# A change to a kernel

A Trainium2 kernel in Tile. Each change is traced through the code before it is run; then its result is given, and at the end why.

## The inputs

From the reference program:

~~~python
kernel_name = 'mk_seq_preln_d2_jaxref_r8_d3afc8'
~~~

The reference program's inputs, by name, type and shape:

~~~text
L0_attn_x: float32 [8, 512, 128]
L0_attn_wq: float32 [128, 16, 64]
L0_attn_bq: float32 [16, 64]
L0_attn_wk: float32 [128, 16, 64]
L0_attn_bk: float32 [16, 64]
L0_attn_wv: float32 [128, 16, 64]
L0_attn_bv: float32 [16, 64]
L0_attn_wo: float32 [16, 64, 128]
L0_attn_bo: float32 [128]
L0_ffn_w_gate: float32 [352, 128]
L0_ffn_w_up: float32 [352, 128]
L0_ffn_w_down: float32 [128, 352]
L1_attn_Wq: float32 [128, 16, 8]
L1_attn_Wk: float32 [128, 16, 8]
L1_attn_Wv: float32 [128, 16, 8]
L1_attn_Wout: float32 [16, 8, 128]
L1_ffn_norm_w: float32 [128]
L1_ffn_w1: float32 [512, 128]
L1_ffn_w3: float32 [512, 128]
L1_ffn_w2: float32 [128, 512]
L1_ffn_gate_w: float32 [8, 128]
L1_ffn_a1: float32 [8, 16, 128]
L1_ffn_b1: float32 [8, 512, 16]
L1_ffn_a3: float32 [8, 16, 128]
L1_ffn_b3: float32 [8, 512, 16]
L1_ffn_a2: float32 [8, 16, 512]
L1_ffn_b2: float32 [8, 128, 16]
~~~

## The kernel

This version passes the check below. Parts that the changes do not touch are left out, as marked.

~~~python
from contextlib import ExitStack
import concourse.bass as bass
import concourse.tile as tile
from concourse import mybir
from concourse._compat import with_exitstack
from concourse.bass import ts
from concourse.masks import make_identity
F32 = mybir.dt.float32
F32R = mybir.dt.float32r
BF16 = mybir.dt.bfloat16
U32 = mybir.dt.uint32
AF = mybir.ActivationFunctionType
ALU = mybir.AluOpType
AX = mybir.AxisListType
P = 128
NB = 8
S = 512
NT = S // P
D = 128
HD0 = 1024
NC0 = HD0 // P
FF = 352
FP = 384
NF0 = FP // P
H1 = 16
NG = 4
E = 8
R = 16
FM = 512
NFM = FM // P
VW = 10
NEG = -1.0e30
class View:
    def __init__(self, buf, shape, path=()):
        self.buf, self.shape, self.path = buf, tuple(shape), path
    def _new(self, shape, *step):
        return View(self.buf, shape, (*self.path, step))
    def __getitem__(self, key):
        keys = key if isinstance(key, tuple) else (key,)
        shape, at = [], 0
        for k in keys:
            n = self.shape[at]
            if isinstance(k, slice):
                shape.append(len(range(*k.indices(n))))
            elif not isinstance(k, int):
                shape.append(k.size)
            at += 1
        return self._new((*shape, *self.shape[at:]), "__getitem__", (key,), {})
    def rearrange(self, pattern, **sizes):
        left, right = pattern.split("->")
        asked, at = dict(sizes), 0
        for group in _groups(left):
            n, free = self.shape[at], []
            for name in group:
                if name in sizes:
                    n //= sizes[name]
                else:
                    free.append(name)
            for name in free:
                sizes[name] = n
            at += 1
        shape = []
        for group in _groups(right):
            n = 1
            for name in group:
                n *= sizes[name]
            shape.append(n)
        return self._new(shape, "rearrange", (pattern,), asked)
    def unsqueeze(self, d):
        return self._new((*self.shape[:d], 1, *self.shape[d:]), "unsqueeze", (d,), {})
    def to_broadcast(self, shape):
        return self._new(shape, "to_broadcast", (list(shape),), {})
    def bitcast(self, dtype):
        return self._new(self.shape, "bitcast", (dtype,), {})
    def real(self):
        v = self.buf.place
        for name, a, k in self.path:
            v = getattr(v, name)(*a, **k)
        return v
# ... lines 80 to 93 left out
    def __init__(self, tag=None, place=None):
        self.tag, self.place = tag, place
        self.writer, self.readers = None, []
        self.first, self.users = None, {}
class Step:
    def __init__(self, number, engine, lane):
        self.number, self.engine, self.rank, self.lane = number, engine, 0.0, lane
        self.calls, self.needs, self.takes, self.uses = [], {}, [], {}
        self.cost, self.slow, self.port = 0.0, 0.0, False
        self.start = self.end = None
TWO_PORTS = ("tensor_tensor", "scalar_tensor_tensor", "tensor_scalar")
class Plan:
    HOP = {"tensor": 0.1, "gpsimd": 0.1, "vector": 0.1, "scalar": 0.1, "sync": 0.2}
    def __init__(self, nc):
        self.nc, self.steps, self.open = nc, [], None
        self.lane, self.tags, self.psum = None, {}, ()
        self.engines = {n: Engine(self, n) for n in (*self.HOP, "either")}
    def tag(self, name, places):
        self.tags[name] = list(places)
    def tile(self, tag, shape):
        buf = Buf(tag)
        place = self.tags[tag][0]
        v = View(buf, place.shape)
        whole = list(place.shape[1:])
        n, have = 1, 1
        for s in shape[1:]:
            n *= s
        for s in whole:
            have *= s
        if list(shape[1:]) != whole:
            if len(whole) > 1:
                names = " ".join(f"a{i}" for i in range(len(whole)))
                v = v.rearrange(f"p {names} -> p ({names})")
            if n != have:
                v = v[:, 0:n]
            if len(shape) > 2:
                names = [f"b{i}" for i in range(len(shape) - 1)]
                v = v.rearrange(
                    f"p ({' '.join(names)}) -> p {' '.join(names)}", **dict(zip(names, shape[1:]))
                )
        return v[0 : shape[0]] if shape[0] != P else v
    def fixed(self, place):
        return View(Buf(place=place), place.shape)
    def one_go(self):
        return OneGo(self)
    def together(self):
        return Together(self)
    def span(self, lane, low, high):
        return Span(self, lane, low, high)
    def add(self, engine, method, a, k):
        step = self.open
        if step is None:
# ... lines 146 to 162 left out
        elif engine in ("vector", "either") and method in TWO_PORTS and _free(out[0]) >= 64:
# ... lines 164 to 170 left out
    def reads(self, step, buf):
        assert buf.writer is not None or buf.tag is None
        if buf.writer is not None and buf.writer is not step:
            step.needs[buf.writer] = True
        buf.readers.append(step)
        self.used(step, buf)
    def writes(self, step, buf):
        for s in (buf.writer, *buf.readers):
            if s is not None and s is not step:
                step.needs[s] = True
        buf.writer, buf.readers = step, []
        if buf.first is None and buf.tag is not None:
            buf.first = step
            step.takes.append(buf)
        self.used(step, buf)
    def used(self, step, buf):
        buf.users[step] = True
        step.uses[buf] = True
    def ordered(self):
        free = {tag: list(range(len(places))) for tag, places in self.tags.items()}
        slots = {}
        left = {s: len(s.needs) for s in self.steps}
        then = {s: [] for s in self.steps}
        for s in self.steps:
# ... lines 195 to 197 left out
        for s in self.steps:
            for b in s.uses:
                users[b] = len(b.users)
        ready_at = {s: 0.0 for s in self.steps}
        waiting = {e: [] for e in self.engines}
# ... lines 203 to 205 left out
        turns = {}
        for s in sorted(self.steps, key=lambda s: (s.rank, s.number), reverse=True):
            for b in s.takes:
                turns.setdefault((s.lane, b.tag), []).append(b)
        busy = dict.fromkeys(self.engines, 0.0)
        port = 0.0
        ends = []
        now, done, order, stuck = 0.0, 0, [], False
        while done < len(self.steps):
            for e in self.HOP:
                while busy[e] <= now:
                    best, kept = None, set()
                    shared = waiting["either"] if e in ("vector", "gpsimd") else []
                    ready = [s for s in (*waiting[e], *shared) if ready_at[s] <= now]
                    for s in sorted(ready, key=lambda s: (s.rank, s.number)):
                        if s.port and port > now:
# ... lines 222 to 225 left out
                        if not all(
                            all(b in turns[s.lane, t][-len(bs) :] for b in bs)
                            for t, bs in asked.items()
                        ):
                            continue
                        if all(
                            (t not in kept or stuck) and len(free[t]) >= len(bs) for t, bs in asked.items()
                        ):
                            best = s
                            break
                        kept.update(asked)
                    if best is None:
                        break
                    s, stuck = best, False
                    waiting[s.engine].remove(s)
                    if s.engine == "either":
                        s.engine = e
                        s.cost = s.slow if e == "gpsimd" else s.cost
                    for b in s.takes:
                        slots[b] = free[b.tag].pop(0)
                        turns[s.lane, b.tag].remove(b)
                    s.start, s.end = now, now + s.cost + (2.0 if e == "sync" else 0.0)
                    busy[e] = now + s.cost
                    if s.port:
# ... lines 250 to 253 left out
                    for n in then[s]:
                        left[n] -= 1
                        hop = self.HOP[e] if n.engine != e or e == "sync" else 0.0
                        ready_at[n] = max(ready_at[n], s.end + hop)
                        if not left[n]:
                            waiting[n.engine].append(n)
            times = [t for t, _, _ in ends if t > now]
            times += [busy[e] for e in self.HOP if busy[e] > now]
            times += [port] if port > now else []
            times += [ready_at[s] for w in waiting.values() for s in w if ready_at[s] > now]
            if done < len(self.steps):
                assert times or not stuck, "no step can go on"
                stuck = not times
# ... lines 267 to 279 left out
    def issue(self):
        for s in self.ordered():
            for b in s.takes:
                b.place = self.tags[b.tag][self.slots[b]]
            e = getattr(self.nc, s.engine)
            for method, a, k in s.calls:
                if method is None:
                    continue
                a = [x.real() if isinstance(x, View) else x for x in a]
                k = {n: x.real() if isinstance(x, View) else x for n, x in k.items()}
                getattr(e, method)(*a, **k)
class OneGo:
    def __init__(self, plan):
        self.plan = plan
    def __enter__(self):
        p = self.plan
        assert p.open is None
        p.open = Step(len(p.steps), None, p.lane)
        p.steps.append(p.open)
    def __exit__(self, *_):
        self.plan.open = None
class Together:
    def __init__(self, plan):
        self.plan = plan
    def __enter__(self):
        self.first = len(self.plan.steps)
    def __exit__(self, *_):
        some = self.plan.steps[self.first :]
        for s in some[1:]:
            for n in s.needs:
                if n not in some:
                    some[0].needs[n] = True
class Span:
    def __init__(self, plan, lane, low, high):
        self.plan, self.lane, self.low, self.high = plan, lane, low, high
    def __enter__(self):
        self.plan.lane = self.lane
        self.first = len(self.plan.steps)
    def __exit__(self, *_):
        steps = self.plan.steps[self.first :]
        total, done = sum(s.cost for s in steps) or 1.0, 0.0
        for s in steps:
            s.rank = self.low + (self.high - self.low) * done / total
            done += s.cost
class Nc:
    def __init__(self, plan):
        for name, engine in plan.engines.items():
            setattr(self, name, engine)
class Engine:
    def __init__(self, plan, name):
        self.plan, self.name = plan, name
    def __getattr__(self, method):
        return lambda *a, **k: self.plan.add(self.name, method, a, k)
LAG = 1.0
DENSE = 1.1
def _free(v):
    n = 1
    for s in v.shape[1:]:
        n *= s
    return n
def cost(engine, method, out, ins, a, k):
    n = _free(out)
    wide = max([n] + [_free(v) for v in ins])
    if engine == "tensor":
        if method == "transpose":
            return 0.12
        lhs, rhs = (list(a) + [k.get("lhsT"), k.get("rhs")])[1:3]
        rows, cols, n = lhs.shape[0], _free(lhs), _free(rhs)
        if BF16 in (getattr(lhs, "dtype", None), getattr(rhs, "dtype", None)):
            return 0.08
        if rows == 32:
            return 0.055 + n * 0.125e-3
        if rows <= 64:
            return 0.09 + n * 0.25e-3
        if n < 16:
            return 0.2
        if cols < 64:
            return 0.035 + n * 0.42e-3
        return DENSE * (0.04 + n * 1.66e-3)
    if engine == "vector":
        if method == "reciprocal":
            return 0.06 + n * 6.3e-3
        if method == "tensor_scalar":
            return 0.14 + n * 0.57e-3
        if method == "bn_stats":
            return 0.21
        return 0.12 + wide * 1.05e-3
    if engine == "scalar":
        at_each = [k.get(w) for w in ("bias", "scale")]
        return 0.13 + wide * 0.79e-3 + sum(
            t for v, t in zip(at_each, (0.05, 0.1)) if v is not None and not isinstance(v, float)
        )
    if engine == "gpsimd":
        if method == "affine_select":
            return 0.42
        if method == "memset":
            return 0.12
        if k.get("op") == ALU.pow or ALU.pow in a:
            return 1.15
        return 0.1 + n * 2.3e-3
    return 0.62
LANES = ("linear", "fp4", "attention", "routing")
SBUF = (
    ("x", [P, NT, D], 6, F32),
    *((f"st {lane}", [P, NT, 6], 1, F32) for lane in LANES),
    *((f"mv {lane}", [P, NT, 2], 2, F32) for lane in LANES),
    *((f"s4 {lane}", [P, NT], 10, F32) for lane in LANES),
    ("s1", [P, 1], 8, F32),
    ("xn", [P, NT, D], 1, F32),
    ("xnT", [P, S], 1, F32),
    ("kf", [P, S], 2, F32),
    ("qf", [P, S], 7, F32),
    ("z", [P, S], 3, F32),
    ("r", [P, S], 1, F32),
    ("y", [P, S], 2, F32),
    ("wk_o", [P, D], 5, F32),
    ("xf", [P, NT, D], 2, F32),
    ("xfT", [P, S], 1, F32),
    ("sc", [P, 44], 4, F32),
    ("qa", [P, 704], 2, F32),
    ("h", [P, 2, FF], 2, F32),
    ("hq", [P, 2, FP], 2, F32),
    ("hqT", [P, NF0, P], 2, F32),
    ("xa", [P, NT, D], 1, F32),
    ("xr", [P, NT, D], 1, F32),
    ("xaT", [P, S], 1, F32),
    ("qk", [P, 2, S], 2, F32R),
    ("on", [P, NT, D], 1, F32),
    ("oT", [P, NT, P], 2, F32),
    ("mx", [P, 4, NT], 2, F32),
    ("m2", [P, 4, 2, NT], 2, F32R),
    ("mr", [32, P], 2, F32R),
    ("rz", [P, NT * 4], 2, F32),
    ("pr", [P, 2, S], 4, F32),
    ("tT", [P, S], 1, F32),
    ("pb", [P, NT, E], 1, F32),
    ("mk", [P, 2, S], 1, BF16),
    ("top", [P, 2, NT], 1, F32),
    ("oh", [P, NT, E], 2, F32),
    ("ohr", [P, NT, E, R], 1, BF16),
# ... lines 420 to 455 left out
):
    dev = tc.nc
    plan = Plan(dev)
    PSUM = bass.MemoryType.PSUM
    const = ctx.enter_context(tc.tile_pool(name="const", bufs=1))
    sums = ctx.enter_context(tc.tile_pool(name="sums", bufs=1, space=PSUM))
    def places(name, shape, count, dtype=F32, pool=None):
        plan.tag(name, [
            (pool or const).tile(list(shape), dtype, name=f"{name}_{i}", tag=f"{name}_{i}")
            for i in range(count)
        ])
    plan.psum = ("pair", "mid", "ahead")
    places("pair", [P, 2, 512], 2, pool=sums)
    places("mid", [P, 512], 1, pool=sums)
    places("ahead", [P, 512], 3, pool=sums)
    dev.vector.memset(plan.tags["mid"][0], 0.0)
    for name, shape, count, dtype in SBUF:
        places(name, shape, count, dtype)
    def load(name, src, queue=dev.sync):
        t = const.tile(list(src.shape), F32, name=name, tag=name)
        queue.dma_start(t, src)
        return t
    def load_x(b):
        t = plan.tile("x", [P, NT, D])
        if b == 0:
            plan.add("sync", None, (t,), {})
        else:
            plan.engines["sync"].dma_start(t, x[b].rearrange("(t p) d -> p t d", p=P))
        return t
    dev.sync.dma_start(plan.tags["x"][0], x[0].rearrange("(t p) d -> p t d", p=P))
    bqkv_sb = load("bqkv_sb", bqkv)
    wk_sb = load("wk_sb", wk)
    wv_sb = load("wv_sb", wv)
    wq_sb = load("wq_sb", wq)
    wo_sb = load("wo_sb", wo.rearrange("(c p) o -> p c o", p=P), dev.scalar)
    bo_sb = load("bo_sb", bo.rearrange("(o i) -> o i", i=1), dev.scalar)
    wst = plan.tags["um"][0].rearrange("p a b s -> p (a b s)")[:, 0 : 3 * NF0 * D].rearrange(
        "p (i c d) -> p i c d", i=3, c=NF0
    )
    dev.gpsimd.memset(wst[:, 0:2, 2, :], 0.0)
    dev.gpsimd.memset(wst[:, 2, 2, :], 0.0)
    for i, w in enumerate((w_gate, w_up)):
        dev.sync.dma_start(wst[:, i, 0:2, :], w[0:256].rearrange("(c p) d -> p c d", p=P))
        dev.sync.dma_start(wst[0:96, i, 2, :], w[256:FF])
    dev.sync.dma_start(wst[:, 2].rearrange("p c d -> p (c d)")[:, 0:FF], w_down)
    wide = plan.tags["act"][0].rearrange("p i (h c) -> p i h c", c=32)
    for i, w in enumerate((aq, ak)):
        dev.sync.dma_start(wide[:, i], w.rearrange("d (h c) -> d h c", c=32))
    aqk_sb = const.tile([P, 2, H1, 8], F32, name="aqk_sb", tag="aqk_sb")
    dev.gpsimd.tensor_copy(aqk_sb, wide[:, :, :, 0:8])
    aq_sb, ak_sb = (aqk_sb[:, i].rearrange("p h c -> p (h c)") for i in range(2))
    av_sb = load("av_sb", av)
    aout_sb = load("aout_sb", aout)
    one_row_sb = load("one_row_sb", one_row)
    nw_sb = load("nw_sb", norm_w)
    gw_sb = load("gw_sb", gwt)
    w1_sb = load("w1_sb", w1t)
    w3_sb = load("w3_sb", w3t)
    w2_sb = load("w2_sb", w2t.rearrange("(c p) d -> p c d", p=P))
    a1_sb = load("a1_sb", a1t)
    a3_sb = load("a3_sb", a3t)
    a2_sb = load("a2_sb", a2t.rearrange("(c p) e -> p c e", p=P))
    b1_sb = load("b1_sb", b1)
    b3_sb = load("b3_sb", b3)
    b2_sb = load("b2_sb", b2)
    ident = const.tile([P, P], F32, name="ident", tag="ident")
    make_identity(dev, ident)
    ident16 = const.tile([P, P], BF16, name="ident16", tag="ident16")
    dev.vector.tensor_copy(ident16, ident)
    mask_q = const.tile([P, P], BF16, name="mask_q", tag="mask_q")
    dev.gpsimd.memset(mask_q, 0.0)
    dev.gpsimd.affine_select(
        out=mask_q, in_=mask_q, pattern=[[-1, P]], compare_op=ALU.is_ge,
        fill=NEG, base=0, channel_multiplier=1,
    )
    neghalf = const.tile([P, NT], F32, name="neghalf", tag="neghalf")
    dev.gpsimd.memset(neghalf, -0.5)
    rank = const.tile([P, NT, E], F32, name="rank", tag="rank")
    for e in range(E):
        dev.gpsimd.memset(rank[:, :, e : e + 1], float(E - e))
    eps_sb = const.tile([P, 1], F32, name="eps_sb", tag="eps_sb")
    dev.gpsimd.memset(eps_sb, 1e-6)
    one_sb = const.tile([P, 1], F32, name="one_sb", tag="one_sb")
    dev.gpsimd.memset(one_sb, 1.0)
    vas = [const.tile([P, NT, H1, VW], F32, name=f"va{i}", tag=f"va{i}") for i in range(2)]
    for t in vas:
        dev.gpsimd.memset(t, 0.0)
        dev.gpsimd.memset(t[:, :, :, 8:9], 1.0)
    NKT = 4
    kTs = [const.tile([P, S], F32R, name=f"kT{i}", tag=f"kT{i}") for i in range(NKT)]
    qTs = [const.tile([P, S], F32R, name=f"qT{i}", tag=f"qT{i}") for i in range(NKT)]
    for some, value in ((kTs, 1.0), (qTs[1::2], 0.0)):
        for t in some:
            dev.vector.tensor_scalar(t, wq_sb[:, 0:S], 0.0, value, ALU.mult, ALU.add)
    wT = const.tile([P, 3, NF0, P], F32, name="wT", tag="wT")
    nc = Nc(plan)
    vas = [plan.fixed(t) for t in vas]
    kTs = [plan.fixed(t) for t in kTs]
    qTs = [plan.fixed(t) for t in qTs]
    wT = plan.fixed(wT)
    memory = ctx.enter_context(tc.tile_pool(name="memory", bufs=1, space=bass.MemoryType.DRAM))
    stacks = [
        plan.fixed(memory.tile([2, 4, P, S], F32, name=f"stacks{i}", tag=f"stacks{i}"))
        for i in range(2)
    ]
    wst = plan.fixed(wst)
    one_go, together, new = plan.one_go, plan.together, plan.tile
    xs = {}
    def rsqrt_plus(src, eps):
        t = new(f"s4 {plan.lane}", [P, NT])
        nc.vector.tensor_scalar(t, src, eps, None, ALU.add)
        o = new(f"s4 {plan.lane}", [P, NT])
        nc.gpsimd.tensor_tensor(o, t, neghalf, ALU.pow)
        return o
    def ln_stats(xt):
        st = new(f"st {plan.lane}", [P, NT, 6])
        mv = new(f"mv {plan.lane}", [P, NT, 2])
        for t in range(NT):
            nc.vector.bn_stats(st[:, t, :], xt[:, t, :])
        for t in range(NT):
            nc.vector.bn_aggr(mv[:, t, :], st[:, t, :])
        return mv, rsqrt_plus(mv[:, :, 1], 1e-5)
    def ln_apply(dst, xt, mv, rstd):
        off = new(f"s4 {plan.lane}", [P, NT])
        nc.vector.scalar_tensor_tensor(off, mv[:, :, 0], -1.0, rstd, ALU.mult, ALU.mult)
        for t in range(NT):
            nc.scalar.activation(
                dst[:, t, :], xt[:, t, :], AF.Identity,
                bias=off[:, t : t + 1], scale=rstd[:, t : t + 1],
            )
    def transposed(src, n, tag):
        pt = new(tag, [P, 512])
        with one_go():
            for t in range(n):
                nc.tensor.transpose(pt[:, ts(t, P)], src[:, t, :], ident)
        return pt[:, 0 : n * P]
    def normed_T(xt, tag, xn_tag, xnT_tag):
        xn = new(xn_tag, [P, NT, D])
        ln_apply(xn, xt, *ln_stats(xt))
        xnT = new(xnT_tag, [P, S])
        nc.scalar.copy(xnT, transposed(xn, NT, tag))
        return xnT
    def swish(dst, gate, up):
        nc.scalar.activation(dst, gate, AF.Tanh, scale=0.5)
        nc.vector.scalar_tensor_tensor(dst, dst, 1.0, gate, ALU.add, ALU.mult)
        nc.vector.scalar_tensor_tensor(dst, dst, 0.5, up, ALU.mult, ALU.mult)
    def linear_attention(b):
        xnT = normed_T(xs[b], "ahead", "xn", "xnT")
        def elu(c, i, w, tag, **accum):
            pw = new("ahead", [P, S])
            nc.tensor.matmul(pw, w[:, ts(c, P)], xnT, start=True, stop=True)
            f = new(tag, [P, S])
            bias = bqkv_sb[:, i, c : c + 1]
            nc.scalar.activation(f, pw, AF.Relu, bias=bias)
            nc.scalar.activation(pw, pw, AF.Exp, bias=bias)
            nc.vector.scalar_tensor_tensor(f, pw, -1.0, f, ALU.add, ALU.min, **accum)
            return f
        def features(c):
            ks, kv = new("s1", [P, 1]), new("s1", [P, 1])
            kf = elu(c, 1, wk_sb, "kf", accum_out=ks)
            nc.vector.tensor_scalar(ks, ks, float(S), None, ALU.add)
            pw = new("ahead", [P, S])
            nc.tensor.matmul(pw, wv_sb[:, ts(c, P)], xnT, start=True, stop=True)
            nc.vector.scalar_tensor_tensor(pw, kf, 1.0, pw, ALU.add, ALU.mult, accum_out=kv)
            nc.vector.scalar_tensor_tensor(
                kv, ks, bqkv_sb[:, 2, c : c + 1], kv, ALU.mult, ALU.add
            )
            qf = elu(c, 0, wq_sb, "qf")
            nc.scalar.activation(qf, qf, AF.Identity, bias=one_sb)
            z = new("z", [P, S])
            nc.scalar.activation(z, qf, AF.Identity, bias=eps_sb, scale=ks)
            wk_o = new("wk_o", [P, D])
            nc.scalar.activation(wk_o, wo_sb[:, c, :], AF.Copy, scale=kv)
            return qf, z, wk_o
        def products(c):
            (q0, z0, w0), (q1, z1, w1) = features(c), features(c + 1)
            r = new("r", [P, S])
            nc.either.tensor_tensor(r, z0, z1, ALU.mult)
            nc.either.tensor_tensor(q0, q0, z1, ALU.mult)
            nc.either.tensor_tensor(q1, q1, z0, ALU.mult)
            for part in (slice(0, 256), slice(256, S)):
                nc.vector.reciprocal(r[:, part], r[:, part])
            nc.either.tensor_tensor(q0, q0, r, ALU.mult)
            nc.either.tensor_tensor(q1, q1, r, ALU.mult)
            return [(w0, q0), (w1, q1)]
        return [p for c in range(0, NC0, 2) for p in products(c)]
    def linear_out(b, pairs):
        y = new("y", [P, S])
        for half in range(2):
            po = new("ahead", [P, S])
            with together():
                for i, (wk_o, qz) in enumerate(pairs[4 * half : 4 * half + 4]):
                    nc.tensor.matmul(po, wk_o, qz, start=(i == 0), stop=(i == 3))
            if half == 0:
                nc.scalar.activation(y, po, AF.Identity, bias=bo_sb)
            else:
                nc.vector.tensor_tensor(y, po, y, ALU.add)
        g = new("y", [P, S])
        nc.scalar.activation(g, y, AF.Square)
        nc.vector.tensor_scalar(g, g, 0.044715, 1.0, ALU.mult, ALU.add)
        nc.either.tensor_tensor(g, g, y, ALU.mult)
        nc.scalar.activation(g, g, AF.Tanh, scale=0.7978845608028654)
        nc.vector.scalar_tensor_tensor(g, g, 1.0, y, ALU.add, ALU.mult)
        pt = transposed(g.rearrange("p (t d) -> p t d", t=NT), NT, "ahead")
        xf = xs[b].rearrange("p t d -> p (t d)")
        nc.vector.scalar_tensor_tensor(xf, pt, 0.5, xf, ALU.mult, ALU.add)
    def quantised(dst, src):
        rows = dst.shape[1]
        n = src.shape[1]
        nb = n // 16
# ... lines 666 to 669 left out
        m = new("qa", [P, n])
        nc.vector.tensor_reduce(sc, src3, AX.X, ALU.max, apply_absolute_value=True)
        nc.vector.tensor_scalar(sc, sc, 1.0 / 6.0, 1e-12, ALU.mult, ALU.max)
        nc.vector.reciprocal(rs, sc)
        nc.vector.tensor_scalar(rs, rs, 1.0 - 2.0 ** -24, None, ALU.mult)
        nc.either.tensor_tensor(
            a.rearrange("p (k i) -> p k i", i=16), src3,
            rs.unsqueeze(2).to_broadcast([P, nb, 16]), ALU.mult,
        )
        nc.vector.tensor_scalar(
            m.bitcast(U32), a.bitcast(U32), 0x7F800000, None, ALU.bitwise_and
        )
        nc.vector.tensor_scalar(m, m, 1.0, 1.5 * 2.0 ** 22, ALU.max, ALU.mult)
        nc.either.tensor_tensor(a, a, m, ALU.add)
        nc.either.tensor_tensor(a, a, m, ALU.subtract)
        nc.either.tensor_tensor(
            dst, a.rearrange("p (a k i) -> p a k i", a=rows, i=16),
            sc.rearrange("p (a k) -> p a k", a=rows).unsqueeze(3).to_broadcast(
                [P, rows, nb // rows, 16]
            ),
            ALU.mult,
        )
    def fp4_weights():
        for i in range(3):
            wqt = new("hq", [P, NF0, D])
            quantised(
                wqt.rearrange("p (w c) (k i) -> p w (c k) i", w=1, i=16),
                wst[:, i].rearrange("p c d -> p (c d)"),
            )
            nc.scalar.copy(
                wT[:, i].rearrange("p c m -> p (c m)"), transposed(wqt, NF0, "ahead")
            )
    def fp4_feed_forward(b):
# ... lines 703 to 710 left out
        for half in range(2):
            h = new("h", [P, 2, FF])
            for j in range(2):
                t = 2 * half + j
                pg2 = new("pair", [P, 2, 512])
                pgu = [pg2[:, i, 0:FF] for i in range(2)]
                with one_go():
                    for i in range(2):
                        nc.tensor.matmul(
                            pgu[i], xqT[:, ts(t, P)],
                            wT[:, i].rearrange("p c m -> p (c m)")[:, 0:FF],
                            start=True, stop=True,
                        )
                swish(h[:, j, :], *pgu)
            hq = new("hq", [P, 2, FP])
            nc.gpsimd.memset(hq[:, :, FF:FP], 0.0)
            quantised(
                hq[:, :, 0:FF].rearrange("p t (k i) -> p t k i", i=16),
# ... lines 729 to 731 left out
            for j in range(2):
                hqT = new("hqT", [P, NF0, P])
                nc.scalar.copy(
                    hqT.rearrange("p c m -> p (c m)"),
                    transposed(
                        hq[:, j, :].rearrange("p (c m) -> p c m", c=NF0), NF0, "ahead"
                    ),
                )
                hqTs.append(hqT)
            pd = new("ahead", [P, 2, D])
            with together():
                for j in range(2):
                    for c in range(NF0):
                        nc.tensor.matmul(
                            pd[:, j, :], hqTs[j][:, c, :], wT[:, 2, c, :],
                            start=(c == 0), stop=(c == NF0 - 1),
                        )
            some = xs[b][:, 2 * half : 2 * half + 2, :]
            nc.vector.tensor_tensor(some, pd, some, ALU.add)
    def projected(b):
        xnT = normed_T(xs[b], "ahead", "xa", "xaT")
        pqk = new("pair", [P, 2, S])
        nc.tensor.matmul(pqk[:, 0, :], aq_sb, xnT, start=True, stop=True)
        nc.tensor.matmul(pqk[:, 1, :], ak_sb, xnT, start=True, stop=True)
        upper, lower = new("qk", [P, 2, S]), new("qk", [P, 2, S])
        nc.scalar.copy(upper, pqk)
        nc.vector.tensor_tensor(lower, pqk, upper.bitcast(F32), ALU.subtract)
        pv = new("ahead", [P, S])
        with one_go():
            for t in range(NT):
                nc.tensor.matmul(
                    pv[:, ts(t, P)], xnT[:, ts(t, P)], av_sb, start=True, stop=True
                )
        nc.scalar.copy(
            vas[b % 2].rearrange("p t h c -> p (t h) c")[:, :, 0:8],
            pv.rearrange("p (k c) -> p k c", c=8),
        )
        for c in range(4):
            with one_go():
                for which, half in enumerate((c // 2, c % 2)):
                    nc.sync.dma_start(
                        stacks[b % 2][which, c], (upper, lower)[half].bitcast(F32)[:, which, :]
                    )
    def duo(ts_, n, i):
        return ts_[(2 * n + i) % NKT]
    def stack(i, h):
        return slice(64 * h + 32 * i, 64 * h + 32 * i + 32)
    def spread(n):
        rows = 32 * (n % NG)
        for i in range(2):
            with one_go():
                for h in range(2):
                    mine = slice(rows + 16 * i + 8 * h, rows + 16 * i + 8 * h + 8)
                    for which, dst in enumerate((qTs, kTs)):
                        nc.sync.dma_start(
                            duo(dst, n, i).bitcast(F32)[stack(i, h), :],
                            stacks[n // NG % 2][which, :, mine, :],
                        )
    def largest(n, t, mx):
        w = (t + 1) * P
        pscs = [new("pair", [P, 2, 512]) for _ in range(2)]
        with one_go():
            for i, psc in enumerate(pscs):
                for h in range(2):
                    rows = stack(i, h)
                    nc.tensor.matmul(
                        psc[:, h, 0:w], duo(qTs, n, i)[rows, ts(t, P)],
                        duo(kTs, n, i)[rows, 0:w], start=True, stop=False,
                    )
            for psc in pscs:
                for h in range(2):
                    nc.tensor.matmul(
                        psc[:, h, ts(t, P)], ident16, mask_q, start=False, stop=True
                    )
        for i, psc in enumerate(pscs):
            nc.vector.tensor_reduce(
                mx[:, 2 * i : 2 * i + 2, t], psc[:, :, 0:w], AX.X, ALU.max, negate=True
            )
    def to_queries(n, mx):
        m2 = new("m2", [P, 4, 2, NT])
        nc.vector.tensor_copy(m2[:, :, 0, :], mx)
        nc.vector.tensor_tensor(m2[:, :, 1, :], mx, m2.bitcast(F32)[:, :, 0, :], ALU.subtract)
        pt = new("ahead", [P, S])
        nc.tensor.transpose(
            pt[0:32, 0:P], m2.bitcast(F32).rearrange("p j k t -> p (j k t)"), ident
        )
        mr = new("mr", [32, P])
        nc.scalar.copy(mr, pt[0:32, 0:P])
        with one_go():
            for j in range(4):
                i, h = j // 2, j % 2
                row = 64 * h + 32 * (1 - i)
                nc.sync.dma_start(
                    duo(qTs, n, i).bitcast(F32)[row : row + 2, :],
                    mr.bitcast(F32)[8 * j : 8 * j + 8, :],
                )
    def scores(n, t, i):
        w = S - t * P
        psc = new("pair", [P, 2, 512])
        with one_go():
            for h in range(2):
                rows = slice(64 * h, 64 * h + (64 if i else 34))
                nc.tensor.matmul(
                    psc[:, h, 0:w], duo(kTs, n, i)[rows, ts(t, P)],
                    duo(qTs, n, i)[rows, t * P : S], start=True, stop=True,
                )
        pr = new("pr", [P, 2, S])
        nc.scalar.activation(pr[:, :, 0:w], psc[:, :, 0:w], AF.Exp, scale=8.0 ** -0.5)
        nc.gpsimd.affine_select(
            out=pr[:, :, 0:P], in_=pr[:, :, 0:P], pattern=[[0, 2], [1, P]],
            compare_op=ALU.is_ge, fill=0.0, base=0, channel_multiplier=-1,
        )
        return pr
    def group(n, on):
        b, g = n // NG, n % NG
        more = n + 1 < NG * NB
        if more:
            begin(n + 1)
            mx = new("mx", [P, 4, NT])
        po = new("mid", [P, S])
        for t in range(NT):
            if more:
                largest(n + 1, t, mx)
            prs = [scores(n, t, i) for i in range(2)]
            with one_go():
                for j in range(4):
                    nc.tensor.matmul(
                        po[32 * j : 32 * j + VW, t * P : S], vas[b % 2][:, t, 4 * g + j, :],
                        prs[j // 2][:, j % 2, 0 : S - t * P],
                        start=(t == 0), stop=(t == NT - 1),
                    )
        if more:
            to_queries(n + 1, mx)
        oT = new("oT", [P, NT, P])
        nc.scalar.copy(oT.rearrange("p t q -> p (t q)"), po)
        pt = transposed(oT, NT, "ahead").rearrange("p (k c) -> p k c", c=32)
        rz = new("rz", [P, NT * 4])
        nc.vector.reciprocal(rz, pt[:, :, 8])
        nc.vector.tensor_tensor(
            on.rearrange("p t (h c) -> p t h c", c=8)[:, :, 4 * g : 4 * g + 4, :],
            pt.rearrange("p (t j) c -> p t j c", t=NT)[:, :, :, 0:8],
            rz.rearrange("p (t j) -> p t j", t=NT).unsqueeze(3).to_broadcast([P, NT, 4, 8]),
            ALU.mult,
        )
    def to_model(b, on):
        onT = new("oT", [P, NT, P]).rearrange("p t q -> p (t q)")
        nc.scalar.copy(onT, transposed(on, NT, "ahead"))
        pa = new("ahead", [P, NT, D])
        with one_go():
            for t in range(NT):
                nc.tensor.matmul(
                    pa[:, t, :], onT[:, ts(t, P)], aout_sb, start=True, stop=True
                )
        nc.vector.tensor_tensor(xs[b], pa, xs[b], ALU.add)
    def begin(n):
        if n % NG == 0:
            projected(n // NG)
        spread(n)
    def causal_attention(b):
        on = new("on", [P, NT, D])
        for n in range(NG * b, NG * b + NG):
            group(n, on)
        to_model(b, on)
    def first_maxima():
        begin(0)
        mx = new("mx", [P, 4, NT])
        for t in range(NT):
            largest(0, t, mx)
        to_queries(0, mx)
    given = {}
    def routed(b):
        mv, rstd = ln_stats(xs[b])
        ms = new(f"s4 {plan.lane}", [P, NT])
        nc.vector.tensor_tensor(ms, rstd, rstd, ALU.mult)
# ... lines 906 to 910 left out
        tT = new("tT", [P, S])
        nc.scalar.activation(tT, transposed(nx, NT, "ahead"), AF.Copy, scale=nw_sb)
        pg = new("ahead", [P, NT, E])
        with one_go():
            for t in range(NT):
                nc.tensor.matmul(pg[:, t, :], tT[:, ts(t, P)], gw_sb, start=True, stop=True)
        def per_expert(v):
            return v.unsqueeze(2).to_broadcast([P, NT, E])
        def reduced(src, op):
            o = new(f"s4 {plan.lane}", [P, NT])
            nc.vector.tensor_reduce(o, src, AX.X, op)
            return o
        pb = new("pb", [P, NT, E])
        nc.vector.tensor_tensor(pb, pg, per_expert(reduced(pg, ALU.max)), ALU.subtract)
        nc.scalar.activation(pb, pb, AF.Exp)
        gs = reduced(pb, ALU.add)
        nc.vector.reciprocal(gs, gs)
        nc.vector.tensor_tensor(pb, pb, per_expert(gs), ALU.mult)
        mk = new("mk", [P, 2, S])
        top = new("top", [P, 2, NT])
        for k in range(2):
            nc.vector.tensor_reduce(top[:, k, :], pb, AX.X, ALU.max)
            oh = new("oh", [P, NT, E])
            nc.vector.tensor_tensor(oh, pb, per_expert(top[:, k, :]), ALU.is_equal)
            nc.vector.tensor_tensor(oh, oh, rank, ALU.mult)
            nc.vector.tensor_tensor(oh, oh, per_expert(reduced(oh, ALU.max)), ALU.is_equal)
            if k == 0:
                nc.vector.scalar_tensor_tensor(pb, oh, -2.0, pb, ALU.mult, ALU.add)
            ohr = new("ohr", [P, NT, E, R])
            nc.vector.tensor_copy(ohr, oh.unsqueeze(3).to_broadcast([P, NT, E, R]))
            pm = new("ahead", [P, S])
            with one_go():
                for t in range(NT):
                    nc.tensor.matmul(
                        pm[:, ts(t, P)], ohr[:, t].rearrange("p e r -> p (e r)"), ident16,
                        start=True, stop=True,
                    )
            nc.scalar.copy(mk[:, k, :], pm)
        ws = new(f"s4 {plan.lane}", [P, NT])
        nc.vector.tensor_tensor(ws, top[:, 0, :], top[:, 1, :], ALU.add)
        nc.vector.reciprocal(ws, ws)
        nc.vector.tensor_tensor(top, top, ws.unsqueeze(1).to_broadcast([P, 2, NT]), ALU.mult)
        tw = new("tw", [P, 2, S])
        for k in range(2):
            ptw = new("ahead", [P, S])
            with one_go():
                for t in range(NT):
                    nc.tensor.transpose(
                        ptw[:, ts(t, P)], top[:, k, t : t + 1].to_broadcast([P, P]), ident
                    )
            nc.scalar.copy(tw[:, k, :], ptw)
        given[b] = (tT, mk, tw)
    def experts(b):
# ... lines 964 to 966 left out
        nc.vector.tensor_tensor(dm, mk[:, 1, :], mk[:, 0, :], ALU.subtract)
        for i, a in enumerate((a1_sb, a3_sb)):
            pu = new("ahead", [P, S])
            nc.tensor.matmul(pu, a, tT, start=True, stop=True)
            for k, m in enumerate((mk[:, 0, :], dm)):
                nc.vector.scalar_tensor_tensor(um[:, k, i, :], pu, 2.0, m, ALU.mult, ALU.mult)
        up = ((w1_sb, b1_sb), (w3_sb, b3_sb))
        acts = []
        for f in range(NFM):
            cols = ts(f, P)
            acts.append(new("act", [P, 2, S]))
            ph = [new("ahead", [P, 512]) for _ in range(2)]
            for k in range(2):
                with together():
                    for i, (w, bb) in enumerate(up):
                        if k == 0:
                            nc.tensor.matmul(ph[i], w[:, cols], tT, start=True, stop=False)
                        nc.tensor.matmul(
                            ph[i], bb[:, cols], um[:, k, i, :], start=False, stop=True,
                            skip_group_check=k == 1,
                        )
# ... lines 988 to 991 left out
        for k in range(2):
            pa = new("ahead", [P, S])
            with together():
                for f in range(NFM):
                    nc.tensor.matmul(
                        pa, a2_sb[:, f, :], acts[f][:, k, :], start=(f == 0), stop=(f == NFM - 1)
                    )
# ... lines 999 to 1001 left out
        for a in (*acts, am):
            nc.either.tensor_tensor(a[:, 0, :], a[:, 0, :], a[:, 1, :], ALU.add)
        for half in range(2):
            po = new("ahead", [P, 2, D])
            with together():
                for j in range(2):
                    cols = ts(2 * half + j, P)
                    for f in range(NFM):
                        nc.tensor.matmul(
                            po[:, j, :], acts[f][:, 0, cols], w2_sb[:, f, :],
                            start=(f == 0), stop=False,
                        )
                    nc.tensor.matmul(po[:, j, :], am[:, 0, cols], b2_sb, start=False, stop=True)
            some = xs[b][:, 2 * half : 2 * half + 2, :]
            nc.vector.tensor_tensor(some, po, some, ALU.add)
        nc.sync.dma_start(out[b].rearrange("(t p) d -> p t d", p=P), xs[b])
    def stage(lane, low, high, what, *args):
        with plan.span(lane, low, high):
            return what(*args)
# ... lines 1021 to 1040 left out
def _laid_out(v):
    import numpy as np
    v = {k: np.asarray(a) for k, a in v.items()}
    def heads(w):
        z = np.zeros((D, H1, 32), w.dtype)
        z[:, :, :8] = w
        return z.reshape(D, H1 * 32)
# ... lines 1048 to 1078 left out
def kernel(**inputs):
# ... lines 1080 to 1084 left out
    for i, a in enumerate(_laid_out(inputs)):
        a = np.ascontiguousarray(a)
        arrays[f"in_{i}"] = a
        args.append(
            nc.dram_tensor(f"in_{i}", a.shape, mybir.dt.from_np(a.dtype), kind="ExternalInput").ap()
        )
    args.append(nc.dram_tensor("out_0", (NB, S, D), F32, kind="ExternalOutput").ap())
# ... lines 1092 to 1095 left out
~~~

## The check

Each version is built for the chip and then run in the instruction-level simulator with its race detector on. The run must end, and the outputs must be finite and agree with the reference within bounds. A version can fail by a data race, a semaphore race, a deadlock, NaN or inf, wrong values, a read of memory that it has not written, or a refusal by the build. The simulator fills memory that was never written with NaN and refuses most reads of bytes that still belong to an earlier tile. Tile gives a tile its slot at its first write; tiles of one tag take their slots in the order in which the code first writes them, while other ready work may be reordered; a deadlock over slots is found when the kernel is built.

## Change 1, to the kernel above

~~~diff
--- before.py
+++ after.py
@@ -371,7 +371,7 @@
         )
     if engine == "gpsimd":
         if method == "affine_select":
-            return 0.42
+            return 0.12 + n * 1.2e-3
         if method == "memset":
             return 0.12
         if k.get("op") == ALU.pow or ALU.pow in a:
@@ -789,6 +789,34 @@
                         )
     def largest(n, t, mx):
         w = (t + 1) * P
+        if w <= 256:
+            psc = new("pair", [P, 2, 512])
+            with one_go():
+                for i in range(2):
+                    for h in range(2):
+                        rows = stack(i, h)
+                        nc.tensor.matmul(
+                            psc[:, h, w * i : w * i + w], duo(qTs, n, i)[rows, ts(t, P)],
+                            duo(kTs, n, i)[rows, 0:w], start=True, stop=False,
+                        )
+                    if i == 0:
+                        nc.tensor.matmul(
+                            psc[:, 0, ts(t, P)], ident16, mask_q, start=False, stop=True
+                        )
+                nc.tensor.matmul(
+                    psc[:, 0, w + t * P : 2 * w], ident16, mask_q, start=False, stop=True
+                )
+                both = psc[:, 1, 0 : 2 * w].rearrange("p (i k) -> p i k", i=2)
+                nc.tensor.matmul(
+                    both[:, :, ts(t, P)], ident16,
+                    mask_q.unsqueeze(1).to_broadcast([P, 2, P]), start=False, stop=True,
+                )
+            nc.vector.tensor_reduce(
+                mx[:, :, t].rearrange("p (i h) -> p h i", i=2),
+                psc[:, :, 0 : 2 * w].rearrange("p h (i k) -> p h i k", i=2),
+                AX.X, ALU.max, negate=True,
+            )
+            return
         pscs = [new("pair", [P, 2, 512]) for _ in range(2)]
         with one_go():
             for i, psc in enumerate(pscs):
@@ -825,23 +853,34 @@
                     duo(qTs, n, i).bitcast(F32)[row : row + 2, :],
                     mr.bitcast(F32)[8 * j : 8 * j + 8, :],
                 )
-    def scores(n, t, i):
+    def scores(n, t):
         w = S - t * P
-        psc = new("pair", [P, 2, 512])
-        with one_go():
-            for h in range(2):
-                rows = slice(64 * h, 64 * h + (64 if i else 34))
-                nc.tensor.matmul(
-                    psc[:, h, 0:w], duo(kTs, n, i)[rows, ts(t, P)],
-                    duo(qTs, n, i)[rows, t * P : S], start=True, stop=True,
-                )
-        pr = new("pr", [P, 2, S])
-        nc.scalar.activation(pr[:, :, 0:w], psc[:, :, 0:w], AF.Exp, scale=8.0 ** -0.5)
-        nc.gpsimd.affine_select(
-            out=pr[:, :, 0:P], in_=pr[:, :, 0:P], pattern=[[0, 2], [1, P]],
-            compare_op=ALU.is_ge, fill=0.0, base=0, channel_multiplier=-1,
-        )
-        return pr
+        heads = {}
+        for some in ((0, 1),) if w <= 256 else ((0,), (1,)):
+            k = len(some)
+            psc = new("pair", [P, 2, 512])
+            with one_go():
+                for at, i in enumerate(some):
+                    for h in range(2):
+                        rows = slice(64 * h, 64 * h + (64 if i else 34))
+                        nc.tensor.matmul(
+                            psc[:, h, w * at : w * at + w], duo(kTs, n, i)[rows, ts(t, P)],
+                            duo(qTs, n, i)[rows, t * P : S], start=True, stop=True,
+                        )
+            pr = new("pr", [P, 2, k, w])
+            nc.scalar.activation(
+                pr.rearrange("p h k w -> p h (k w)"), psc[:, :, 0 : k * w], AF.Exp,
+                scale=8.0 ** -0.5,
+            )
+            first = pr.rearrange("p h k w -> p (h k) w")[:, :, 0:P]
+            nc.gpsimd.affine_select(
+                out=first, in_=first, pattern=[[0, 2 * k], [1, P]],
+                compare_op=ALU.is_ge, fill=0.0, base=0, channel_multiplier=-1,
+            )
+            for at, i in enumerate(some):
+                for h in range(2):
+                    heads[2 * i + h] = pr[:, h, at, :]
+        return heads
     def group(n, on):
         b, g = n // NG, n % NG
         more = n + 1 < NG * NB
@@ -852,12 +891,12 @@
         for t in range(NT):
             if more:
                 largest(n + 1, t, mx)
-            prs = [scores(n, t, i) for i in range(2)]
+            prs = scores(n, t)
             with one_go():
                 for j in range(4):
                     nc.tensor.matmul(
                         po[32 * j : 32 * j + VW, t * P : S], vas[b % 2][:, t, 4 * g + j, :],
-                        prs[j // 2][:, j % 2, 0 : S - t * P],
+                        prs[j],
                         start=(t == 0), stop=(t == NT - 1),
                     )
         if more:
~~~

### Trace

1. The hunks in order.
- `cost`: `affine_select` becomes `0.12 + n * 1.2e-3`; this touches only the planner's ranks and issue order.
- `largest`: a new branch for `w <= 256` (t = 0, 1) takes one `pair` tile `[P, 2, 512]` instead of two. Bank h holds i = 0 at columns `0:w` and i = 1 at `w:2w`. Three mask matmuls and one `tensor_reduce` into `mx[:, :, t]` follow.
- `scores`: takes `(n, t)`; for `w <= 256` (t = 2, 3) one `pair` tile and one `pr` tile `[P, 2, k, w]` serve both i. It returns `heads`.
- `group`: the rhs of the `po` matmuls becomes `prs[j]`.

2. `largest`, the layout. Each `psc[:, h, :]` is 512 fp32, one 2 KiB bank. At t = 0, w = 128 and columns 0:256 are used; at t = 1, w = 256 and columns 0:512 fill the bank exactly. `stack(i, h)` gives rows 0:32 for (0,0), 64:96 for (0,1), 32:64 for (1,0) and 96:128 for (1,1). Every output spans 128 partitions.

3. Issue order inside `one_go`, at t = 1:
- M1: bank 0, 0:256, rows 0:32, `start=True, stop=False`
- M2: bank 1, 0:256, rows 64:96, `start=True, stop=False`
- M3: bank 0, 128:256, mask, `start=False, stop=True`
- M4: bank 0, 256:512, rows 32:64, `start=True`
- M5: bank 1, 256:512, rows 96:128, `start=True`
- M6: bank 0, `w + t * P : 2 * w` = 384:512, mask
- M7: bank 1, `both[:, :, ts(t, P)]` = 128:256 and 384:512, mask

At t = 0 the mask ranges are 0:128 (M3), 128:256 (M6), and 0:128 with 128:256 (M7).

4. Do the written-bits survive in bank 0? The Trainium skill, "PSUM — Partial Sum Buffer", states that a matmul with the first flag clears the bits of the whole bank on the quadrants it writes, and that a later matmul without it adds where the bit is set and overwrites where it is clear. M1 sets 0:256 and M3 adds the mask onto 128:256. M4 clears the bank and sets 256:512; the data in 0:256 stays and nothing more accumulates there. M6 adds onto 384:512. Bank 0 holds both masked score blocks.

5. The same question for bank 1. M2 sets 0:256. M5 clears the bank and sets 256:512. M7 adds on 384:512, but on 128:256 the bit is clear, so it overwrites: the diagonal block of head (i = 0, h = 1) becomes `mask_q` alone, 0 or `NEG`. At t = 0 that is the whole range 0:128, so the maximum is 0 for every query. At t = 1 it is the larger of 0 and the maximum over keys 0:128. The value in `mx[:, 1, t]` is no longer the true row maximum for queries 0:256.

6. How far does that travel? `to_queries` puts the negated maximum into spare rows of `qTs`, where `kTs` holds 1.0, so `scores` forms `exp((s - m) * 8 ** -0.5)`. Numerator and the ones column `t[:, :, :, 8:9]` carry the same factor, and `rz` divides it out. A wrong m cancels unless the exponent passes about 88, which needs s - m above about 250, or every term underflows. The input values are not printed; q and k come from a layer-normed row over 8 columns a head. This fault changes outputs only for very large scores, so it is possible, not certain.

7. Two writers in one bank: which row tiles are they? In the old branch `pscs[i][:, h]` gave four banks to the four 32-row tiles, one each. Now bank 0 takes M1 (rows 0:32) and M4 (rows 32:64); bank 1 takes M2 (rows 64:96) and M5 (rows 96:128). The same skill page says that different row tiles may not access one bank at the same time, that software must synchronise them, and that two such writes into one bank and quadrant raise the collision error. Disjoint columns do not help.

8. What separates each pair? All seven matmuls are on the TensorE queue and write one tile, and Tile gives two TensorE instructions queue order only, which does not suffice across row tiles. The Trainium skill, "TensorE: Matmul & The Clock Gate", states that matmuls start and end in program order but that those in different row groups run at once, a few nanoseconds apart. M3 uses `ident16`, all 128 rows, and was placed between M1 and M4 and between M2 and M5. It occupies every row group, so on the array it follows M1 and M2 and precedes M4 and M5. That is a separation by array occupancy; no semaphore wait stands between M1 and M4 or M2 and M5. Whether a full-array matmul counts as synchronisation, the Trainium skill does not say. M3 writes bank 0 only, so the pair M2, M5 in bank 1 has no access of that bank between its members at all. The suspicion stays open as a bank conflict.

9. A second concern in the same lines: M2 leaves its group open with `stop=False` when M5 starts another in bank 1, and M7 overwrites columns whose group was cleared. `experts` passes `skip_group_check`, so a group check exists; M5 and M7 do not pass it. Its rule is not printed.

10. `scores`, packed trips. At t = 2, w = 256, k = 2; at t = 3, w = 128. Order: (i0,h0) rows 0:34 into bank 0, (i0,h1) rows 64:98 into bank 1, (i1,h0) rows 0:64 into bank 0 at `w:2w`, (i1,h1) rows 64:128 into bank 1. Both writers of bank h start at row 64h and need the same row groups, so they are one row tile. Each has `start=True, stop=True` and nothing accumulates, so cleared bits are harmless.

11. `pr`. At t = 0, `[P, 2, 1, 512]` is 1024 elements, the whole place; t = 1 takes 768; t = 2 takes 1024; t = 3 takes 512. The activation writes all of it from `psc[:, :, 0 : k * w]`, which the matmuls wrote in full. `first` has `2 * k` blocks and `pattern=[[0, 2 * k], [1, P]]` matches. `heads[2 * i + h]` equals the old `prs[j // 2][:, j % 2]`, width `S - t * P`. GpSimd touches only SBUF.

12. The new reduce. `mx[:, :, t]` rearranged `p (i h) -> p h i` puts (h, i) at index 2i + h, the index `to_queries` reads with `i, h = j // 2, j % 2`. The input `p h i k` covers 0:2w of both banks, all written; one PSUM input. M7 has 256 output elements within one bank, and its rhs has a zero step over the 2.

13. Slots. Demand on `pair` and `pr` only falls; a trip holds at most two `pr` tiles of four. The parts of `add` that use the cost are left out, and some lines of `ordered`; the printed `reads` and `writes` still record every dependency.

14. Weighing. The row-tile sharing of banks 0 and 1 occurs in `first_maxima`, at `largest(0, 0, mx)`, on every schedule, since `one_go` fixes the order. It comes before any effect of the overwritten block in step 5, which cancels for moderate scores. The group check of step 9 could refuse earlier, but its rule is unseen. If M3 is accepted as separating the row tiles, the version could pass. The forecast is a PSUM bank conflict between M2 and M5 (or M1 and M4).

Verdict before the run: it fails with a data race (chance of passing: 38 in 100).

### Result

The version failed with a data race.

~~~text
PsumBankConflict: PSUM bank conflict (core 0): PE WRITE(pair_1_62) and the earlier PE WRITE(pair_1_62) both use PSUM bank 2, partitions 0-31, and nothing orders them: the earlier instruction is PE instruction #187 and engine PE is only synchronized with PE instructions through #181. PSUM collision: two Tensor Engine matmuls from different row tiles (stationary operands at SBUF partitions 0 and 32, tiling mode 32x128) write the same PSUM bank quadrant (partitions 0-127 and 0-127) without ordering. The PE array runs different row tiles of one tiling mode concurrently; on trn2 this is NRT error 1004 (PSUM_COLLISION) at 4 or more fp32 columns per matmul and silently wrong sums at 1-2 columns.
Prior Instruction I-1166 :  PE Matmult wait:S[DVE_49]>=312 out=[dt.float32@pair_1_62_set:[[1024, 128], [1, 128]]] in=[dt.float32r@kT0_290_set:[[512, 32], [1, 128]], dt.float32r@qT0_294_set:[[512, 32], [1, 128]]] start_tensor_calc=True stop_tensor_calc=False tile_size=(32, 128) tile_position=(0, 0) 
Current Instruction I-1169 :  PE Matmult wait:S[DMAHW5_49]>=96 out=[dt.float32@pair_1_62_set+128:[[1024, 128], [1, 128]]] in=[dt.float32r@kT1_291_set+16384:[[512, 32], [1, 128]], dt.float32r@qT1_295_set+16384:[[512, 32], [1, 128]]] start_tensor_calc=True stop_tensor_calc=False tile_size=(32, 128) tile_position=(32, 0) 
~~~

## Trying a fix

Step 7 found it: I-1166 is M1 (kT0, qT0, rows 0:32), I-1169 is M4 (kT1, qT1, rows 32:64), both in bank 0 of pair_1_62 at t = 0. Each (i, h) needs its own bank; packing t = 0 with t = 1 supplies that and removes step 5's overwrite.

~~~diff
--- before.py
+++ after.py
@@ -791,30 +791,23 @@
         w = (t + 1) * P
         if w <= 256:
-            psc = new("pair", [P, 2, 512])
-            with one_go():
-                for i in range(2):
+            for i in range(2 if t == 0 else 0):
+                psc = new("pair", [P, 2, 512])
+                with one_go():
                     for h in range(2):
                         rows = stack(i, h)
-                        nc.tensor.matmul(
-                            psc[:, h, w * i : w * i + w], duo(qTs, n, i)[rows, ts(t, P)],
-                            duo(kTs, n, i)[rows, 0:w], start=True, stop=False,
-                        )
-                    if i == 0:
-                        nc.tensor.matmul(
-                            psc[:, 0, ts(t, P)], ident16, mask_q, start=False, stop=True
-                        )
-                nc.tensor.matmul(
-                    psc[:, 0, w + t * P : 2 * w], ident16, mask_q, start=False, stop=True
+                        for at, q, k in ((0, 0, P), (P, 0, P), (2 * P, 1, 2 * P)):
+                            nc.tensor.matmul(
+                                psc[:, h, at : at + k], duo(qTs, n, i)[rows, ts(q, P)],
+                                duo(kTs, n, i)[rows, 0:k], start=True, stop=False,
+                            )
+                            nc.tensor.matmul(
+                                psc[:, h, at + k - P : at + k], ident16, mask_q,
+                                start=False, stop=True,
+                            )
+                nc.vector.tensor_reduce(
+                    mx[:, 2 * i : 2 * i + 2, 0:2],
+                    psc.rearrange("p h (t k) -> p h t k", t=2),
+                    AX.X, ALU.max, negate=True,
                 )
-                both = psc[:, 1, 0 : 2 * w].rearrange("p (i k) -> p i k", i=2)
-                nc.tensor.matmul(
-                    both[:, :, ts(t, P)], ident16,
-                    mask_q.unsqueeze(1).to_broadcast([P, 2, P]), start=False, stop=True,
-                )
-            nc.vector.tensor_reduce(
-                mx[:, :, t].rearrange("p (i h) -> p h i", i=2),
-                psc[:, :, 0 : 2 * w].rearrange("p h (i k) -> p h i k", i=2),
-                AX.X, ALU.max, negate=True,
-            )
             return
         pscs = [new("pair", [P, 2, 512]) for _ in range(2)]
~~~

Each bank now receives scores from one row tile only, and each mask follows its own scores before the next start clears the bits. Writing the t = 0 block twice leaves its maximum unchanged and fills 0:256, so one reduce per i covers both trips, still with two pair tiles for t = 0 and 1. The open risks are a full-array mask followed by a 32-row matmul in one bank, and the packed scores, which this run never reached. Chance of passing: 80 in 100.

The patched version passed the check.

The run confirms that the patched version passes, the packed `scores` included, though no run tested that hunk alone; it was not run on a chip. The patch cures the fault and keeps two `pair` tiles and two reduces for t = 0 and 1. It gives up packing both i in one bank, and the score and mask matmuls rise from 14 to 24. "Each (i, h) needs its own bank" is too strong: a wait between the writers would also order them.

## Why change 1 failed

The rule is in the message and in the Trainium skill, "PSUM — Partial Sum Buffer", which agree: different row tiles of one tiling mode may not write one bank × quadrant unsynchronised, whatever the columns. In the first kernel `pscs` gave each row tile its own bank.

An overlap would collide on a chip; no run here shows whether the full-array mask matmul prevents it.

The trace in hindsight. Step 7 and the queue-order part of step 8 decided it. Step 14 put "M2 and M5" first; the message names M1 and M4, which come earlier in issue order. Step 8's "no semaphore wait stands between M1 and M4" is loose but right in what it needs: I-1169 does wait on `S[DMAHW5_49]>=96`, and the message says that nothing orders the two writes. Its claim that M3 separates the pairs on the array was a guess; the checker does not accept M3 as ordering. Step 9's doubt is settled for the build, which did not refuse; M5 and M7 come after the failing matmul in issue order. The overwrite of step 5 was never reached, and the patched version no longer contains it, so how far it travels (step 6) stays untested. Steps 10 and 11 fit the pass of the patched version, which keeps the packed `scores`. Step 13 rested in part on left-out lines of `add` and `ordered`. Step 1's "only the planner's ranks and issue order" is too narrow: in `ordered` the planned times also settle which engine takes an "either" step (`s.engine = e`) and which place a tile gets (`free[b.tag].pop(0)`). The fault does not turn on this, since `one_go` fixes the order of the seven matmuls.

To carry over. When a change packs several small-K matmul outputs into one PSUM bank, list the start partition of each writer's operands per bank and quadrant. Writers from different row tiles of one tiling mode need separate banks or quadrants, or a wait or an explicit drain between them; writers that share one row tile need neither. A full-array matmul between two row tiles is not ordering for the checker. Check too that no other group's `start=True` falls in the same bank and quadrant between a group's first matmul and its last accumulation.
